# A change to a kernel

A Trainium2 kernel in Tile for eight cores. Each change is traced through the code before it is run; then its result is given, and at the end why.

## The inputs

From the reference program:

~~~python
kernel_name = 'mk_seq_postln_d1_jaxref_r8_e239b9'
~~~

The reference program's inputs, by name, type and shape, before any split over the cores:

~~~text
L0_attn_x: bfloat16 [4, 1024, 128]
L0_attn_W_attn: bfloat16 [384, 128]
L0_attn_b_attn: bfloat16 [384]
L0_attn_W_proj: bfloat16 [128, 128]
L0_attn_b_proj: bfloat16 [128]
L0_ffn_Wr: bfloat16 [128, 8]
L0_ffn_br: bfloat16 [8]
L0_ffn_W1: bfloat16 [8, 128, 512]
L0_ffn_b1: bfloat16 [8, 512]
L0_ffn_W2: bfloat16 [8, 512, 128]
L0_ffn_b2: bfloat16 [8, 128]
~~~

## The kernel

This version passes the check below.

~~~python
import math
from contextlib import ExitStack
import ml_dtypes
import numpy as np
import concourse.bass as bass
import concourse.tile as tile
from concourse import mybir
from concourse.kernels.custom_comms.operand import get_peer_info
from concourse.libnrt import ArmIdentity
F32 = mybir.dt.float32
BF16 = mybir.dt.bfloat16
ALU = mybir.AluOpType
ACTF = mybir.ActivationFunctionType
ENG = mybir.EngineType
PSUM = bass.MemoryType.PSUM
T, C, NH, HD, E, H = 1024, 128, 16, 8, 8, 512
NM = 4
NKB = 8
def input_shard_spec():
    return {"L0_attn_x": (("core_a", "core_b"), None, None)}
def _tables():
    theta = 1.0 / 10000.0 ** (2.0 * np.arange(HD // 2, dtype=np.float32) / HD)
    seq = np.arange(1, T + 1, dtype=np.float32)
    ang = np.einsum("n,d->nd", seq, theta).astype(np.float32)
    ang = np.concatenate([ang, ang], axis=-1)
    f = (np.cos(ang) + np.sin(ang)).astype(np.float32)
    fk = np.tile(f.T, (NH, 1))
    k = np.arange(128)[:, None]
    i = np.arange(64)[None, :]
    tri = np.stack([(2 * i + j >= k) for j in range(2)]).astype(np.float32)
    rmask = np.zeros((128, 4), np.float32)
    for p in range(128):
        rmask[p, (p // HD) % 4] = 1.0
    qpos = np.stack([2 * k + j + 256 * np.arange(NM)[None, :] for j in range(2)]).astype(np.float32)
    return np.ascontiguousarray(fk), tri, rmask, np.eye(128, dtype=np.float32), qpos
def phys_of_rank(arm, r):
    base = arm.logical - arm.logical % 8
    for k in range(128):
        a = ArmIdentity(k, n=128)
        if a.logical == base + r:
            return a.pa
    raise AssertionError
ORDER = (0, 3, 2, 1)
F = ORDER[0]
REST = ((2, 2), (4, 4)) if F == 0 else ((0, 4), (4, 2))
SENDS = (ORDER[:2], ORDER[2:3], ORDER[3:])
LIMIT = 70.0 ** 2 * HD
class Task:
    def __init__(self, eng, dur, fn, deps, prio, acq, rel, ready):
        self.eng, self.dur, self.fn, self.prio, self.acq, self.rel, self.ready = eng, dur, fn, prio, acq, rel, ready
        self.deps = [d for d in deps if d is not None]
        self.start = self.end = self.tok = self.alt = None
        self.whole = self.any = False
class Sched:
    WIN = 0.12
    YS = ("y0", "y1", "y2", "y3", "y4")
    def __init__(self, tokens, free):
        self.tokens = {k: [0.0] * n for k, n in tokens.items()}
        self.free = dict(free)
        self.tasks = []
        self.last = self.gate = None
        self.now = 0.0
    def add(self, eng, dur, fn, deps=(), prio=50.0, acq=(), rel=None, ready=0.0):
        t = Task(eng, dur, fn, deps, prio, acq, rel, ready)
        self.tasks.append(t)
        return t
    def slot(self, t, at=0.0):
        c = []
        for i, k in enumerate(t.acq):
            lo = at
            if k[0] == "y":
                if self.gate.start is None:
                    continue
                lo = max(at, self.gate.end + 0.22)
            if self.tokens[k]:
                c.append((max(min(self.tokens[k]), lo), i, k))
        return min(c) if c else None
    def est(self, t):
        e = max(self.free[t.eng], t.ready)
        if t.whole and len(self.tokens["h"]) < 2:
            return None
        for d in t.deps:
            if d.start is None:
                return None
            e = max(e, d.end + (0.13 if d.eng == t.eng == "DVE" else 0.0 if d.eng == t.eng else 0.3 if d.eng == "Pool" else 0.22))
        if t.acq:
            best = self.slot(t)
            if best is None:
                return None
            e = max(e, best[0])
        return e
    def run(self):
        left = list(self.tasks)
        self.tasks = []
        while left:
            by = {}
            for t in left:
                if t.alt and (t.any or self.gate.start is not None):
                    t.eng, t.dur = min(t.alt, key=lambda a: (self.free[a[0]] if self.free[a[0]] > self.now else self.now) + a[1])
                e = self.est(t)
                if e is not None:
                    by.setdefault(t.eng, []).append((e, t))
            assert by, "no task can run"
            pick = None
            for c in by.values():
                lo = min(e for e, _ in c)
                e, t = min(((e, t) for e, t in c if e <= lo + self.WIN), key=lambda x: (x[1].prio, x[0]))
                if pick is None or e < pick[0]:
                    pick = (e, t)
            e, t = pick
            self.now = max(self.now, e)
            left.remove(t)
            t.start = e
            if t.acq:
                k = self.slot(t, e)[2]
                self.tokens[k].remove(min(self.tokens[k]))
                t.tok = k
            r = t.fn(t)
            t.end = e + (r if isinstance(r, float) else t.dur)
            self.free[t.eng] = t.end
            if t.whole:
                for k in ("PE", "ACT", "DVE", "Pool"):
                    self.free[k] = max(self.free[k], t.end)
            if t.rel is not None:
                self.tokens[t.rel.tok].append(t.end + 0.22)
def kernel(tc, ins, outs):
    nc = tc.nc
    x_in = ins["L0_attn_x"][0]
    out = outs[0]
    fk_np, tri_np, rmask_np, id_np, qpos_np = _tables()
    fk_d = nc.inline_tensor(fk_np, name="fk_tab")
    tri_d = nc.inline_tensor(tri_np.astype(ml_dtypes.bfloat16), name="tri_tab")
    rmask_d = nc.inline_tensor(rmask_np, name="rmask_tab")
    id_d = nc.inline_tensor(id_np, name="id_tab")
    qpos_d = nc.inline_tensor(qpos_np, name="qpos_tab")
    jv = nc.sync.snap(nc.sync.partition_id() & 1)
    with ExitStack() as ctx:
        P = lambda name, bufs=1, **kw: ctx.enter_context(tc.tile_pool(name=name, bufs=bufs, **kw))
        cst = P("cst")
        wk = P("wk", 8)
        pp = P("pp", 18)
        hbp = P("hbp", 4)
        sl = P("sl", 1)
        ps_a = P("ps_a", 1, space=PSUM)
        ps_h = P("ps_h", 2, space=PSUM)
        s_ctx = ctx.enter_context(ExitStack())
        ps_2 = s_ctx.enter_context(tc.tile_pool(name="ps_2", bufs=2, space=PSUM))
        ps_1 = s_ctx.enter_context(tc.tile_pool(name="ps_1", bufs=1, space=PSUM))
        C1 = lambda shape, dt, name: cst.tile(shape, dt, name=name)
        xk = C1([128, NKB, C], BF16, "xk")
        wa = C1([128, 3, C], BF16, "wa")
        xq = C1([128, NM, C], BF16, "xq")
        idf = C1([128, 128], F32, "idf")
        fk = C1([128, T], F32, "fk")
        tri = C1([128, 64], BF16, "tri")
        ba = C1([128, 3], BF16, "ba")
        rmask = C1([128, 4], F32, "rmask")
        bv = C1([128, C], BF16, "bv")
        bp = C1([128, C], BF16, "bp")
        wp = C1([128, C], BF16, "wp")
        wr = C1([128, E], BF16, "wr")
        wr0 = C1([128, E], BF16, "wr0")
        w1 = C1([128, E, H], BF16, "w1")
        w1r = C1([128, E, H], BF16, "w1r")
        w2 = C1([128, E, 4, C], BF16, "w2")
        b2p = C1([128, C], BF16, "b2p")
        xv = x_in.rearrange("(m p two) c -> two p m c", two=2, p=128)
        f0, r0, r1 = 256 * F, 128 * REST[0][0], 128 * (REST[1][0] + REST[1][1])
        nc.sync.dma_start(out=xk[:, 2 * F:2 * F + 2, :], in_=x_in[f0:f0 + 256, :].rearrange("(k p) c -> p k c", p=128))
        nc.scalar.dma_start(out=wa[:], in_=ins["L0_attn_W_attn"].rearrange("(s o) c -> o s c", s=3))
        nc.sync.dma_start(out=fk[:, f0:f0 + 256], in_=fk_d[:, f0:f0 + 256])
        nc.sync.dma_start(out=tri[:], in_=tri_d[bass.ds(jv, 1)].squeeze(0))
        nc.sync.dma_start(out=xk[:, r0 // 128:r1 // 128, :], in_=x_in[r0:r1, :].rearrange("(k p) c -> p k c", p=128))
        nc.sync.dma_start(out=fk[:, r0:r1], in_=fk_d[:, r0:r1])
        nc.sync.dma_start(out=xq[:], in_=xv[bass.ds(jv, 1)].squeeze(0))
        nc.sync.dma_start(out=wp[:], in_=ins["L0_attn_W_proj"][:, :])
        nc.sync.dma_start(out=idf[:], in_=id_d[:, :])
        nc.sync.dma_start(out=w1[0:127], in_=ins["L0_ffn_W1"][:, 0:127, :].rearrange("e d h -> d e h"))
        nc.sync.dma_start(out=w1r[:], in_=ins["L0_ffn_W1"][:, 127, :].partition_broadcast(128))
        nc.sync.dma_start(out=w1[127:128, :, :], in_=ins["L0_ffn_b1"].rearrange("e (o h) -> o e h", o=1))
        nc.sync.dma_start(out=w2[:], in_=ins["L0_ffn_W2"].rearrange("e (p c) d -> p e c d", c=4))
        qpos = C1([128, NM], F32, "qpos")
        nc.sync.dma_start(out=qpos[:], in_=qpos_d[bass.ds(jv, 1)].squeeze(0))
        idb = C1([128, 128], BF16, "idb")
        zz = C1([128, 512], BF16, "zz")
        kTg = C1([128, 4, T], BF16, "kTg")
        vx = C1([128, NKB, NH, HD + 1], BF16, "vx")
        pd = [C1([128, NH, 128], BF16, f"pd{i}") for i in range(2)]
        xTb = [C1([128, C], BF16, f"xTb{m}") for m in range(NM)]
        gT = [C1([128, 128], BF16, f"gT{m}") for m in range(NM)]
        x1T = [C1([128, C], F32, f"x1T{m}") for m in range(NM)]
        mhalf = C1([128, 1], F32, "mhalf")
        eps = C1([128, 1], F32, "eps")
        hm = C1([128, NH], BF16, "hm")
        hone = C1([NH, 1], F32, "hone")
        land = [C1([128, 8, C], BF16, f"land{m}") for m in range(NM)]
        nc.vector.memset(zz[:], 0.0)
        for g in range(4):
            nc.vector.memset(kTg[:, g, f0:f0 + 256], 0.0)
        nc.vector.memset(pd[0][:], 0.0)
        nc.vector.memset(vx[:, 2 * F:2 * F + 2], 1.0)
        nc.gpsimd.memset(idb[:], 1.0)
        nc.gpsimd.memset(hm[:], 1.0)
        nc.gpsimd.memset(hone[:], 1.0)
        nc.gpsimd.affine_select(idb[:], idb[:], [[-1, 128]], ALU.is_equal, 0.0, base=0, channel_multiplier=1)
        with nc.allow_non_contiguous_dma("small bias columns"):
            nc.gpsimd.dma_start(out=ba[:], in_=ins["L0_attn_b_attn"].rearrange("(s o) -> o s", s=3))
        nc.gpsimd.dma_start(out=rmask[:], in_=rmask_d[:, :])
        nc.gpsimd.affine_select(hm[:], hm[:], [[-HD, NH]], ALU.is_ge, 0.0, base=0, channel_multiplier=1)
        nc.gpsimd.affine_select(hm[:], hm[:], [[HD, NH]], ALU.is_ge, 0.0, base=HD - 1, channel_multiplier=-1)
        nc.gpsimd.dma_start(out=bv[:], in_=ins["L0_attn_b_attn"][256:384].partition_broadcast(128))
        nc.gpsimd.dma_start(out=bp[:], in_=ins["L0_attn_b_proj"][:].partition_broadcast(128))
        nc.gpsimd.dma_start(out=wr[0:127], in_=ins["L0_ffn_Wr"][0:127, :])
        nc.gpsimd.dma_start(out=wr0[:], in_=ins["L0_ffn_Wr"][127, :].partition_broadcast(128))
        nc.gpsimd.dma_start(out=wr[127:128], in_=ins["L0_ffn_br"][:].rearrange("(o e) -> o e", o=1))
        nc.scalar.activation(pd[1][:].rearrange("p h q -> p (h q)").rearrange("p (a b) -> p a b", b=512),
                             zz[:].unsqueeze(1).to_broadcast([128, 4, 512]), ACTF.Copy)
        for b0, bn in REST:
            for g in range(4):
                nc.gpsimd.memset(kTg[:, g, 128 * b0:128 * (b0 + bn)], 0.0)
            nc.gpsimd.memset(vx[:, b0:b0 + bn], 1.0)
        nc.gpsimd.memset(b2p[:], 0.0)
        nc.gpsimd.dma_start(out=b2p[0:8, :], in_=ins["L0_ffn_b2"][:, :])
        for t in gT:
            nc.gpsimd.memset(t[:], 0.0)
        for t in xTb + x1T:
            nc.gpsimd.memset(t[96:128], 1.0)
        nc.gpsimd.memset(mhalf[:], -0.5)
        nc.gpsimd.memset(eps[:], 1e-5)
        baf = C1([128, 3], F32, "baf")
        wrf = C1([128, E], F32, "wrf")
        wT = C1([128, 3, C], BF16, "wT")
        wpT = C1([128, C], BF16, "wpT")
        xkT = C1([128, T], BF16, "xkT")
        kT = C1([128, T], BF16, "kT")
        qT = C1([128, 512], BF16, "qT")
        qm = C1([128, NM, 4, 128], BF16, "qm")
        xr = C1([128, NM, C], F32, "xr")
        nc.gpsimd.tensor_tensor(xr[:], xq[:], bp[:].unsqueeze(1).to_broadcast([128, NM, C]), op=ALU.add)
        nc.gpsimd.tensor_copy(wrf[:], wr[:])
        nc.gpsimd.tensor_tensor(wrf[0:127], wr[0:127], wr0[0:127], op=ALU.subtract)
        for t in land:
            nc.gpsimd.memset(t[:], 0.0)
        scale = 1.0 / math.sqrt(HD)
        warm = []
        def warm_up(n, w=512):
            if not warm:
                warm.append(ps_1.tile([128, 512], F32, name="warm", tag="s"))
            for _ in range(n):
                nc.tensor.matmul(warm[0][:, 0:w], zz[:, 0:128], zz[:, 0:w], start=True, stop=True)
        sc = Sched({"h": 2, "s2": 2, "s1": 1, "acc": 1, **{k: 1 for k in Sched.YS}},
                   {"PE": 3.3, "ACT": 3.9, "DVE": 3.0, "Pool": 17.0, "none": 0.0})
        psum = {"h": ps_h, "s2": ps_2, "s1": ps_1, "acc": ps_a}
        add = sc.add
        HY = ("h",) + Sched.YS
        XA, XB = 3.3, 6.0
        def ptile(t, shape, dt, name):
            if t.tok[0] == "y":
                if not psum.get("y"):
                    s_ctx.close()
                    psum["y"] = P("ps_y", 1, space=PSUM)
                t.tile = psum["y"].tile(shape, dt, name=name, tag=t.tok)
                return t.tile
            tag = {"h": "h", "acc": "acc"}.get(t.tok, "s")
            t.tile = psum[t.tok].tile(shape, dt, name=name, tag=tag)
            return t.tile
        def wt_fn(t):
            pt = ptile(t, [128, 3, C], BF16, "pt")
            for k in range(3):
                nc.tensor.transpose(pt[:, k, :], wa[:, k, :], idb[:])
        t_baf = add("DVE", 0.1, lambda t: nc.vector.tensor_copy(baf[:], ba[:]) and None, prio=0, ready=4.0)
        t_wt = add("PE", 0.3, wt_fn, prio=0, acq=("h",), ready=3.4)
        t_w = add("ACT", 0.37, lambda t: nc.scalar.copy(wT[:], t_wt.tile[:]) and None, [t_wt], 0, rel=t_wt)
        t_x, t_k, t_g, t_v, t_q = {}, {}, {}, {}, {}
        for n, ready in ((2, 3.7), (1, 5.2), (1, 6.4)):
            add("PE", 0.33 * n, lambda t, n=n: warm_up(n, 384), [t_wt], 15, ready=ready)
        def keys_T(k0, n, ready, prio):
            def fn(t):
                px = ptile(t, [128, 512], BF16, "px")
                for q in range(n):
                    nc.tensor.transpose(px[:, q * 128:(q + 1) * 128], xk[:, k0 + q, :], idb[:])
            a = add("PE", 0.07 * n, fn, prio=prio, acq=("h",), ready=ready)
            b = add("DVE", 0.07 * n + 0.07, lambda t: nc.vector.tensor_copy(
                xkT[:, k0 * 128:(k0 + n) * 128], a.tile[:, 0:n * 128]) and None, [a], prio, rel=a)
            for q in range(n):
                t_x[k0 + q] = b
        def keys_K(k0, n, prio, ready=0.0):
            w, sl = n * 128, slice(k0 * 128, (k0 + n) * 128)
            def fn(t):
                pk = ptile(t, [128, 512], F32, "pk")
                nc.tensor.matmul(pk[:, 0:w], wT[:, 1, :], xkT[:, sl], start=True, stop=True)
            a = add("PE", 0.066 * n, fn, [t_w] + [t_x[k0 + q] for q in range(n)], prio, acq=("h",))
            b = add("DVE", 0.13 * n + 0.13, lambda t: nc.vector.scalar_tensor_tensor(
                kT[:, sl], a.tile[:, 0:w], baf[:, 1:2], fk[:, sl], op0=ALU.add, op1=ALU.mult) and None,
                [a, t_baf], prio, rel=a, ready=ready)
            def gfn(t, g0):
                for g in (g0, g0 + 1):
                    r = slice(32 * g, 32 * g + 32)
                    nc.vector.tensor_copy(kTg[r, g, sl], kT[r, sl])
            c = [add("DVE", 0.065 * n + 0.14, lambda t, g0=g0: gfn(t, g0), [b], prio + 0.1 * g0) for g0 in (0, 2)]
            for q in range(n):
                t_k[k0 + q], t_g[k0 + q] = b, c
        def keys_V(k0, n, prio):
            def fn(t):
                pv = ptile(t, [128, 4, C], F32, "pv")
                for q in range(n):
                    nc.tensor.matmul(pv[:, q, :], xkT[:, (k0 + q) * 128:(k0 + q + 1) * 128], wT[:, 2, :], start=True, stop=True)
            a = add("PE", 0.068 * n, fn, [t_w] + [t_x[k0 + q] for q in range(n)], prio, acq=("h",))
            b = add("DVE", 0.14 * n + 0.07, lambda t: nc.vector.tensor_tensor(
                vx[:, k0:k0 + n, :, 0:HD],
                a.tile[:, 0:n].rearrange("p k (h d) -> p k h d", h=NH),
                bv[:].rearrange("p (h d) -> p h d", h=NH).unsqueeze(1).to_broadcast([128, n, NH, HD]),
                op=ALU.add) and None, [a], prio, rel=a, ready=5.0)
            for q in range(n):
                t_v[k0 + q] = b
        def queries(m, prio, act=False):
            def fn(t):
                pq = ptile(t, [128, 128], F32, "pq")
                nc.tensor.matmul(pq[:], wT[:, 0, :], xkT[:, bass.ds(jpe + 256 * m, 128, 2)], start=True, stop=True)
            sl = slice(128 * m, 128 * m + 128)
            a = add("PE", 0.07, fn, [t_w, t_x[2 * m], t_x[2 * m + 1]], prio, acq=("h",))
            b = add("DVE", 0.26, lambda t: nc.vector.scalar_tensor_tensor(
                qT[:, sl], a.tile[:], baf[:, 0:1], fk[:, bass.ds(jdv + 256 * m, 128, 2)],
                op0=ALU.add, op1=ALU.mult) and None, [a, t_baf], prio, rel=a)
            def mfn(t, rs):
                for r in rs:
                    if t.eng == "ACT":
                        nc.scalar.activation(qm[:, m, r, :], qT[:, sl], ACTF.Copy, scale=rmask[:, r:r + 1])
                    else:
                        nc.vector.tensor_scalar(qm[:, m, r, :], qT[:, sl], rmask[:, r:r + 1], None, op0=ALU.mult)
            if act:
                t_q[m] = [add("ACT", 0.87, lambda t: mfn(t, (0, 1, 2)), [b], prio), add("DVE", 0.17, lambda t: mfn(t, (3,)), [b], 1.15)]
            else:
                t_q[m] = [add("DVE", 0.65, lambda t: mfn(t, range(4)), [b], prio)]
        keys_T(2 * F, 2, XA, 0)
        queries(F, 0, act=True)
        keys_K(2 * F, 2, 1)
        keys_V(2 * F, 2, 6)
        if F == 0:
            keys_T(4, 4, XB, 2)
            queries(3, 3)
            keys_T(2, 2, XB, 4)
            keys_K(2, 2, 5, ready=7.5)
            keys_V(2, 2, 6.5)
            keys_K(4, 4, 7, ready=7.5)
            keys_V(4, 4, 8)
        else:
            keys_T(0, 4, XB, 2)
            keys_K(0, 4, 3, ready=7.5)
            keys_V(0, 4, 6.5)
            keys_T(4, 2, XB, 7)
            keys_K(4, 2, 7.5)
            keys_V(4, 2, 8)
        for i, m in enumerate(ORDER[1:]):
            if m not in t_q:
                queries(m, 12 + i)
        def wp_fn(t):
            nc.tensor.transpose(ptile(t, [128, C], BF16, "ptp")[:], wp[:], idb[:])
        a = add("PE", 0.07, wp_fn, prio=9, acq=("h",), ready=9.0)
        t_wp = add("DVE", 0.13, lambda t, a=a: nc.vector.tensor_copy(wpT[:], a.tile[:]) and None, [a], 9, rel=a)
        t_w1 = [add("DVE", 0.34, lambda t, e=e: (nc.vector if t.eng == "DVE" else nc.gpsimd).tensor_tensor(
            w1[0:127, e, :], w1[0:127, e, :], w1r[0:127, e, :], op=ALU.subtract) and None, prio=34, ready=17.0)
            for e in range(E)]
        for t in t_w1:
            t.alt, t.any = (("DVE", 0.34), ("Pool", 1.15)), True
        items = []
        for n, m in enumerate(ORDER):
            kbs = [0, 1, 2, 3, 6, 7, 4, 5] if n == 1 and m == 3 else [2 * m, 2 * m + 1] + list(range(2 * m))
            for kb in kbs:
                items += [(n, m, kb, g) for g in ((0, 2) if kb == 2 * m + 1 else range(4))]
        bursts, i = [], 0
        while i < len(items):
            k = (2, 2, 1)[len(bursts) % 3]
            bursts.append(items[i:i + k])
            i += k
        is_half = lambda it: it[2] == 2 * it[1] + 1
        def runs(burst):
            r, k = [], 0
            key = lambda it: (it[0], is_half(it))
            while k < len(burst):
                l = k
                while l < len(burst) and key(burst[l]) == key(burst[k]):
                    l += 1
                r.append((k, l))
                k = l
            return r
        accs, nleft, t_av = {}, {m: 0 for m in ORDER}, {m: [] for m in ORDER}
        prev_s, prev_e, half_av = None, None, {}
        live_s, live_p, live_y = [], [], []
        for i, burst in enumerate(bursts):
            def s_fn(t, burst=burst):
                s = ptile(t, [128, 2 if t.tok == "s2" else 1, 512], F32, "s")
                live_s.append(s)
                for k, (n, m, kb, g) in enumerate(burst):
                    ks = slice(kb * 128, (kb + 1) * 128)
                    if is_half(burst[k]):
                        for gi in range(2):
                            nc.tensor.matmul(s[:, k, 256 * gi:256 * gi + 256].rearrange("p (r q) -> p r q", r=4),
                                             kTg[:, g + gi, ks], qm[:, m, :, 64:128], start=True, stop=True)
                    else:
                        nc.tensor.matmul(s[:, k, :].rearrange("p (r q) -> p r q", r=4), kTg[:, g, ks], qm[:, m, :, :],
                                         start=True, stop=True)
            deps = [prev_s] + [d for it in burst for d in t_g[it[2]][it[3] // 2:(it[3] + is_half(it)) // 2 + 1]] + [d for it in burst for d in t_q[it[1]]]
            ts = prev_s = add("PE", 0.265 * len(burst), s_fn, deps, 20 + i * 0.01, acq=("s1" if i % 3 == 2 else "s2",))
            rr = runs(burst)
            ph = {}
            for ri, (k0, k1) in enumerate(rr):
                n, m, kb, g0 = burst[k0]
                half, nk = is_half(burst[k0]), k1 - k0
                lastrun = ri == len(rr) - 1
                if half:
                    o = pd[n % 2][:, 4 * g0:4 * g0 + 8 * nk, 64:128]
                    def e_fn(t, o=o, ts=ts, k0=k0, k1=k1, lastrun=lastrun):
                        if lastrun:
                            live_s.remove(ts.tile)
                        nc.scalar.activation(o, ts.tile[:, k0:k1, :].rearrange("p k (h q) -> p (k h) q", q=64), ACTF.Exp, scale=scale)
                    te = add("ACT", 0.427 * nk + 0.05, e_fn, [ts, prev_e] + half_av.get((n - 2), []), 20 + i * 0.01, rel=ts if lastrun else None)
                    prev_e = te
                    tm = add("DVE", 0.27 * nk + 0.07, lambda t, o=o, nk=nk: (nc.vector if t.eng == "DVE" else nc.gpsimd).tensor_tensor(
                        o, o, tri[:].unsqueeze(1).to_broadcast([128, 8 * nk, 64]), op=ALU.mult) and None, [te], 4.5 if n == 0 else 18)
                    tm.alt, tm.any = (("DVE", 0.27 * nk + 0.07), ("Pool", 1.02 * nk + 0.09)), True
                    tms = [tm]
                else:
                    def e_fn(t, ts=ts, k0=k0, k1=k1, ph=ph, lastrun=lastrun):
                        if lastrun:
                            live_s.remove(ts.tile)
                        live_p.append((ph, k0, k1))
                        if "p" not in ph:
                            ph["p"] = pp.tile([128, 8, 128], BF16, name="p")
                        nc.scalar.activation(ph["p"][:, 4 * k0:4 * k1, :], ts.tile[:, k0:k1, :].rearrange("p k (r q) -> p (k r) q", r=4),
                                             ACTF.Exp, scale=scale)
                    te = add("ACT", 0.427 * nk + 0.05, e_fn, [ts, prev_e], 20 + i * 0.01, rel=ts if lastrun else None)
                    prev_e = te
                    dk = [k for k in range(k0, k1) if burst[k][2] == 2 * m]
                    tms = [te]
                    if dk:
                        def m_fn(t, ph=ph, dk=dk):
                            o = ph["p"][:, 4 * dk[0]:4 * dk[-1] + 4, 0:64]
                            (nc.vector if t.eng == "DVE" else nc.gpsimd).tensor_tensor(
                                o, o, tri[:].unsqueeze(1).to_broadcast([128, 4 * len(dk), 64]), op=ALU.mult)
                        tms = [add("DVE", 0.135 * len(dk) + 0.09, m_fn, [te], 4.5 if n == 0 else 18)]
                        tms[0].alt, tms[0].any = (("DVE", 0.135 * len(dk) + 0.09), ("Pool", 0.51 * len(dk) + 0.09)), True
                nleft[m] += 1
                def av_fn(t, burst=burst, k0=k0, k1=k1, ph=ph, n=n, m=m, half=half):
                    first = m not in accs
                    if first:
                        accs[m] = ps_a.tile([128, NH, HD + 1], F32, name="acc", tag="acc")
                    nleft[m] -= 1
                    if not half:
                        live_p.remove((ph, k0, k1))
                    for k in range(k0, k1):
                        kb, g = burst[k][2], burst[k][3]
                        for hh in range(8 if half else 4):
                            h = 4 * g + hh
                            nc.tensor.matmul(accs[m][:, h, :], pd[n % 2][:, h, :] if half else ph["p"][:, 4 * k + hh, :], vx[:, kb, h, :],
                                             start=(first and k == k0 and hh == 0), stop=nleft[m] == 0, skip_group_check=True)
                ta = add("PE", 0.025 * nk * (8 if half else 4), av_fn,
                         tms + [t_v[burst[k][2]] for k in range(k0, k1)] + t_av[m][:1], 25 + i * 0.01,
                         acq=() if t_av[m] else ("acc",))
                t_av[m].append(ta)
                if half:
                    half_av.setdefault(n, []).append(ta)
        W = lambda shape, dt, name: wk.tile(shape, dt, name=name)
        gd = {}
        def sq_task(name, src, n):
            gd[name] = C1([128, n], BF16, name)
            return add("DVE", n * 0.00055 + 0.07, lambda t: nc.vector.tensor_tensor(gd[name][:], src[:], src[:], op=ALU.mult) and None,
                       list(t_k.values()) if n == T else sum(t_q.values(), []), 2.5)
        def max_task(name, c, o, nb, dep):
            def n_fn(t):
                nc.tensor.matmul(ptile(t, [NH, 512], F32, "nr")[:], hm[:], gd[name][:, 512 * c:512 * c + 512], start=True, stop=True)
            a = add("PE", 0.3, n_fn, [dep], 2.5, acq=("h",))
            return add("DVE", 0.6, lambda t: nc.vector.tensor_reduce(
                o, a.tile[:].rearrange("p (b n) -> p b n", b=nb), mybir.AxisListType.X, ALU.max) and None, [a], 2.5, rel=a)
        kn = C1([NH, NKB], F32, "kn")
        qn = C1([NH, NKB], F32, "qn")
        gfl = C1([1, 1], F32, "gfl")
        tk, tq = sq_task("ksq", kT, T), sq_task("qsq", qT, 512)
        gm = [max_task("ksq", 0, kn[:, 0:4], 4, tk), max_task("ksq", 1, kn[:, 4:8], 4, tk), max_task("qsq", 0, qn[:], 8, tq)]
        def pr_fn(t):
            kc, pr = W([NH, NKB], F32, "kc"), W([NH, NKB], F32, "pr")
            nc.vector.tensor_tensor_scan(kc[:], kn[:], kn[:], 0.0, ALU.max, ALU.max)
            nc.vector.tensor_tensor(pr[:], kc[:], qn[:], op=ALU.mult)
            gd["f"] = W([NH, 1], F32, "gf")
            nc.vector.tensor_scalar(pr[:], pr[:], LIMIT, None, op0=ALU.is_gt, op1=ALU.add, accum_out=gd["f"][:])
        def bd_fn(t):
            nc.tensor.matmul(ptile(t, [1, 1], F32, "bd")[:], gd["f"][:], hone[:], start=True, stop=True)
        a = add("DVE", 0.4, pr_fn, gm, 2.5)
        t_bd = add("PE", 0.1, bd_fn, [a], 2.5, acq=("h",))
        t_fl = add("DVE", 0.1, lambda t: nc.vector.tensor_copy(gfl[:], t_bd.tile[:]) and None, [t_bd], 2.5, rel=t_bd)
        def slow_attention():
            S1 = lambda shape, dt, name: sl.tile(shape, dt, name=name)
            kidx = S1([128, T], F32, "kidx")
            nc.gpsimd.iota(kidx[:], [[1, T]], base=0, channel_multiplier=0, allow_small_or_imprecise_dtypes=True)
            ys = S1([128, NM, NH, HD], BF16, "ys")
            with tc.For_i(0, NH, 1) as h:
                for m in range(NM):
                    n = 2 * m + 2
                    w = n * 128
                    qh = S1([128, 128], BF16, "qh")
                    nc.vector.tensor_scalar(qh[:], qT[:, 128 * m:128 * m + 128], hm[:, bass.ds(h, 1)], None, op0=ALU.mult)
                    s = S1([128, T], F32, "ss")
                    nc.vector.tensor_scalar(s[:, 0:w], kidx[:, 0:w], qpos[:, m:m + 1], -1e38, op0=ALU.is_gt, op1=ALU.mult)
                    for c in range(0, w, 512):
                        cw = min(512, w - c)
                        sp = ps_h.tile([128, 512], F32, name="sp", tag="h")
                        nc.tensor.matmul(sp[:, 0:cw], qh[:], kT[:, c:c + cw], start=True, stop=True)
                        nc.vector.tensor_tensor(s[:, c:c + cw], s[:, c:c + cw], sp[:, 0:cw], op=ALU.add)
                    nb = S1([128, 1], F32, "nb")
                    nc.vector.tensor_reduce(nb[:], s[:, 0:w], mybir.AxisListType.X, ALU.max)
                    nc.vector.tensor_scalar(nb[:], nb[:], -scale, None, op0=ALU.mult)
                    pe = S1([128, T], BF16, "pe")
                    den = S1([128, 1], F32, "den")
                    nc.scalar.activation(pe[:, 0:w], s[:, 0:w], ACTF.Exp, bias=nb[:], scale=scale, accum_out=den[:])
                    tp = ps_h.tile([128, NKB, 128], BF16, name="tp", tag="h")
                    for k in range(n):
                        nc.tensor.transpose(tp[:, k, :], pe[:, 128 * k:128 * k + 128], idb[:])
                    pT = S1([128, NKB, 128], BF16, "pT")
                    nc.vector.tensor_copy(pT[:, 0:n], tp[:, 0:n])
                    ya = ps_h.tile([128, 1, HD], F32, name="ya", tag="h")
                    for k in range(n):
                        nc.tensor.matmul(ya[:, 0, :], pT[:, k, :], vx[:, k, bass.ds(h, 1), 0:HD].squeeze(1), start=k == 0, stop=k == n - 1)
                    nc.vector.reciprocal(den[:], den[:])
                    nc.vector.tensor_scalar(ys[:, m, bass.ds(h, 1), :], ya[:], den[:], None, op0=ALU.mult)
            for m in range(NM):
                yt = ps_h.tile([128, 128], BF16, name="yt", tag="h")
                nc.tensor.transpose(yt[:], ys[:, m].rearrange("p h d -> p (h d)"), idb[:])
                yS = S1([128, 128], BF16, "yS")
                nc.vector.tensor_copy(yS[:], yt[:])
                zs = ps_h.tile([128, C], F32, name="zs", tag="h")
                nc.tensor.matmul(zs[:], yS[:], wpT[:], start=True, stop=True)
                nc.vector.tensor_tensor(xr[:, m, :], xr[:, m, :], zs[:], op=ALU.add)
            nc.vector.memset(vx[:, :, :, 0:HD], 0.0)
            nc.vector.memset(qm[:], 0.0)
            for t in pd:
                nc.vector.memset(t[:, :, 64:128], 0.0)
            for s in live_s:
                nc.vector.memset(s[:], 0.0)
            for ph, k0, k1 in live_p:
                nc.vector.memset(ph["p"][:, 4 * k0:4 * k1, :], 0.0)
            done = [m for m, _ in live_y]
            for m, acc in accs.items():
                if m not in done:
                    nc.vector.memset(acc[:, :, 0:HD], 0.0)
                    nc.vector.memset(acc[:, :, HD:HD + 1], 1.0)
            for _, y in live_y:
                nc.vector.memset(y[:], 0.0)
        def guard_fn(t):
            flag = nc.values_load(gfl[:].bitcast(mybir.dt.int32))
            with tc.If(flag != 0, preferred_fallthrough_block=False):
                slow_attention()
        t_guard = add("PE", 0.9, guard_fn, [t_fl, t_wp] + list(t_v.values()), 2.5, ready=16.0)
        t_guard.whole = True
        s_last = prev_s
        exs = []
        t_fin = {}
        def post(n, m):
            d = {}
            cp = 10 + n * 0.1 if n < NM - 1 else 9.0
            final, late = n == NM - 1, n >= NM - 2
            def y_fn(t):
                rec = W([128, NH, 1], F32, "rec")
                nc.vector.reciprocal(rec[:], accs[m][:, :, HD:HD + 1])
                d["y"] = W([128, NH, HD], BF16, "y")
                live_y.append((m, d["y"]))
                nc.vector.tensor_tensor(d["y"][:], accs[m][:, :, 0:HD], rec[:].to_broadcast([128, NH, HD]), op=ALU.mult)
            ty = add("DVE", 0.5, y_fn, t_av[m], cp, rel=t_av[m][0])
            if not final:
                t_av[ORDER[n + 1]][0].deps.append(ty)
            def yp_fn(t):
                nc.tensor.transpose(ptile(t, [128, 128], BF16, "yp")[:], d["y"][:].rearrange("p h d -> p (h d)"), idb[:])
            a = add("PE", 0.07, yp_fn, [ty, t_guard], cp, acq=("h",))
            def yT_fn(t, a=a):
                d["yT"] = W([128, 128], BF16, "yT")
                nc.vector.tensor_copy(d["yT"][:], a.tile[:])
            b = add("DVE", 0.13, yT_fn, [a], cp, rel=a)
            def zp_fn(t):
                nc.tensor.matmul(ptile(t, [128, C], F32, "zp")[:], d["yT"][:], wpT[:], start=True, stop=True)
            a = add("PE", 0.07, zp_fn, [b, t_wp], cp, acq=HY)
            def z_fn(t, a=a):
                d["z"] = W([128, C], F32, "z")
                nc.vector.tensor_tensor(d["z"][:], a.tile[:], xr[:, m, :], op=ALU.add)
            b = add("DVE", 0.2, z_fn, [a], cp, rel=a)
            def st_fn(key, zk):
                def fn(t):
                    st = W([128, 6], F32, "st")
                    nc.vector.bn_stats(st[:], d[zk][:])
                    d["mv" + key] = W([128, 2], F32, "mv")
                    nc.vector.bn_aggr(d["mv" + key][:], st[:])
                    if key == "1" or not late:
                        d["ve"] = W([128, 1], F32, "ve")
                        nc.vector.tensor_scalar(d["ve"][:], d["mv" + key][:, 1:2], 1e-5, None, op0=ALU.add)
                return fn
            def pow_fn(t):
                d["rs"] = W([128, 1], F32, "rs")
                nc.gpsimd.tensor_tensor(d["rs"][:], d["ve"][:], mhalf[:], op=ALU.pow)
            b = add("DVE", 0.6, st_fn("1", "z"), [b], cp)
            b = add("Pool", 0.51, pow_fn, [b], cp)
            def x1_fn(t):
                d["x1"] = W([128, C], F32, "x1")
                nc.vector.tensor_scalar(d["x1"][:], d["z"][:], d["mv1"][:, 0:1], d["rs"][:], op0=ALU.subtract, op1=ALU.mult)
            tx1 = add("DVE", 0.26, x1_fn, [b], cp)
            def xp_fn(t):
                nc.tensor.transpose(ptile(t, [128, C], F32, "xp")[:], d["x1"][:], idf[:])
            a = add("PE", 0.14, xp_fn, [tx1], cp, acq=HY)
            cpy = lambda t, o, i: (nc.scalar.copy if t.eng == "ACT" else nc.vector.tensor_copy)(o, i) and None
            txT = add("DVE", 0.2, lambda t, a=a: cpy(t, xTb[m][0:127], a.tile[0:127]), [a], cp)
            b = add("DVE", 0.2, lambda t, a=a: cpy(t, x1T[m][0:127], a.tile[0:127]), [a, txT], cp + 0.02, rel=a)
            txT.alt = b.alt = (("DVE", 0.2), ("ACT", 0.19))
            def lp_fn(t):
                nc.tensor.matmul(ptile(t, [128, E], F32, "lp")[:], x1T[m][:], wrf[:], start=True, stop=True)
            a = add("PE", 0.15, lp_fn, [b], cp, acq=HY)
            def mx_fn(t, a=a):
                d["lg"] = W([128, E], F32, "lg")
                nc.vector.tensor_copy(d["lg"][:], a.tile[:])
                d["top"] = W([128, 8], F32, "top")
                nc.vector.max(d["top"][:], d["lg"][:])
                d["nm"] = W([128, 1], F32, "nm")
                nc.vector.tensor_scalar(d["nm"][:], d["top"][:, 0:1], -1.0, None, op0=ALU.mult)
            b = add("DVE", 0.48, mx_fn, [a], cp, rel=a)
            def ex_fn(t, a=a):
                d["ex"] = W([128, E], F32, "ex")
                nc.scalar.activation(d["ex"][:], d["lg"][:], ACTF.Exp, bias=d["nm"][:])
            b = add("ACT", 0.15, ex_fn, [b], cp)
            exs.append(b)
            def em_fn(t, a=a):
                em, sm = W([128, E], F32, "em"), W([128, 1], F32, "sm")
                nc.vector.scalar_tensor_tensor(em[:], d["lg"][:], d["top"][:, 1:2], d["ex"][:], op0=ALU.is_ge, op1=ALU.mult, accum_out=sm[:])
                nc.vector.reciprocal(sm[:], sm[:])
                d["g"] = W([128, E], F32, "g")
                nc.vector.tensor_scalar(d["g"][:], em[:], sm[:], None, op0=ALU.mult)
            tg = add("DVE", 0.4, em_fn, [b], cp + 0.02)
            def gt_fn(t):
                nc.tensor.transpose(ptile(t, [8, 128], F32, "gtp")[:], d["g"][:], idf[:])
            ag = add("PE", 0.14, gt_fn, [tg], 23, acq=HY)
            tgt = add("DVE", 0.2, lambda t: cpy(t, gT[m][0:8, :], ag.tile[:]), [ag], 17, rel=ag)
            tgt.alt = (("DVE", 0.2), ("ACT", 0.19))
            def b2_fn(t):
                nc.tensor.matmul(ptile(t, [128, C], F32, "b2g")[:], gT[m][:], b2p[:], start=True, stop=True)
            ab = add("PE", 0.07, b2_fn, [tgt], 23, acq=HY)
            def xb_fn(t):
                d["xb"] = W([128, C], F32, "xb")
                nc.vector.tensor_tensor(d["xb"][:], ab.tile[:], d["x1"][:], op=ALU.add)
            tg = add("DVE", 0.2, xb_fn, [ab], 16, rel=ab)
            trel = []
            for e in range(E):
                def hid_fn(t, e=e):
                    if "hbs" not in d:
                        d["hbs"] = hbp.tile([128, E, 4, 128], BF16, name="hbs")
                    hp = ptile(t, [128, 4, 128], F32, "hp")
                    for c in range(4):
                        nc.tensor.matmul(hp[:, c, :], w1[:, e, :].rearrange("p (q c) -> p c q", c=4)[:, c, :], xTb[m][:], start=True, stop=True)
                a = add("PE", 0.27, hid_fn, [txT, t_w1[e]], 40 + n, acq=HY)
                def relu_fn(t, a=a, e=e):
                    if t.eng == "ACT":
                        nc.scalar.activation(d["hbs"][:, e], a.tile[:], ACTF.Relu)
                    else:
                        nc.vector.tensor_scalar(d["hbs"][:, e], a.tile[:], 0.0, None, op0=ALU.max)
                b = add("DVE", 0.6, relu_fn, [a], 35 + n, rel=a)
                b.alt = (("DVE", 0.6), ("ACT", 0.48))
                trel.append(b)
            b = tg
            for es in ((0, 1, 2), (3, 4, 5), (6, 7)) if final else ((0, 1, 2, 3), (4, 5, 6, 7)):
                tmo = prev = None
                for e in es:
                    def out_fn(t, e=e, es=es):
                        if e == es[0]:
                            d["mo"] = {**d.get("mo", {}), es[0]: ptile(t, [128, 4, C], F32, "mo")}
                        mo = d["mo"][es[0]][:, e - es[0], :]
                        for c in range(4):
                            nc.tensor.matmul(mo, d["hbs"][:, e, c, :], w2[:, e, c, :], start=c == 0, stop=c == 3)
                    prev = add("PE", 0.27, out_fn, [trel[k] for k in es] + [prev], 24 + n * 0.1, acq=() if tmo else HY, ready=19.5)
                    tmo = tmo or prev
                for e in es:
                    def acc_fn(t, e=e, es=es):
                        if e == 0:
                            d["z2"] = W([128, C], F32, "z2")
                        nc.vector.scalar_tensor_tensor(d["z2"][:], d["mo"][es[0]][:, e - es[0], :], d["g"][:, e:e + 1],
                                                       d["z2" if e else "xb"][:], op0=ALU.mult, op1=ALU.add)
                    b = add("DVE", 0.26, acc_fn, [b, prev], 9.5 if final else 16, rel=tmo if e == es[-1] else None)
            b = add("DVE", 0.5 if late else 0.6, st_fn("2", "z2"), [b], 9)
            if not late:
                b = add("Pool", 0.51, pow_fn, [b], 9.5)
            else:
                def sd_fn(t):
                    d["sd"] = W([128, 1], F32, "sd")
                    nc.scalar.activation(d["sd"][:], d["mv2"][:, 1:2], ACTF.Sqrt, bias=eps[:])
                b = add("ACT", 0.2, sd_fn, [b, sq[0]], 9)
                def rc_fn(t):
                    d["rs"] = W([128, 1], F32, "rs")
                    nc.vector.reciprocal(d["rs"][:], d["sd"][:])
                b = add("DVE", 0.07, rc_fn, [b], 9)
            t_fin[m] = add("DVE", 0.26, lambda t: nc.vector.tensor_scalar(
                land[m][:, 0, :], d["z2"][:], d["mv2"][:, 0:1], d["rs"][:], op0=ALU.subtract, op1=ALU.mult) and None, [b], 9)
        def sq_fn(t):
            sd0 = W([128, 1], F32, "sd0")
            nc.scalar.activation(sd0[:], eps[:], ACTF.Sqrt)
        sq = [add("ACT", 1.4, sq_fn, prio=37.5)]
        for n, m in enumerate(ORDER):
            post(n, m)
        sq[0].deps = list(exs)
        sc.last, sc.gate = s_last, prev_e
        coll = tc.collective(replica_groups=[list(range(8))], shared_outs=[t[:, 1:8, :] for t in land], sems=len(SENDS))
        ov = out.rearrange("b (m p j) c -> m p b (j c)", m=NM, j=2)
        with coll as cc:
            with tc.manual_schedule(engines={ENG.PE, ENG.Activation, ENG.DVE, ENG.Pool}):
                jpe = nc.tensor.snap(nc.tensor.partition_id() & 1)
                jdv = nc.vector.snap(nc.vector.partition_id() & 1)
                warm_up(4)
                sc.run()
                print("predicted", {k: round(v + 8.6, 1) for k, v in sc.free.items()}, "last exp", prev_e.end + 8.6)
            for recv, ms in zip(cc.sems, SENDS):
                for arm in tc.SwitchCoreId([ENG.Pool], n=128):
                    r = arm.logical % 8
                    tgt = phys_of_rank(arm, 0)
                    if r:
                        info = get_peer_info(arm.pa, tgt)
                        for m in ms:
                            cc.remote_dma(land[m][:, r, :], land[m][:, 0, :], remote_sem=recv,
                                          pid=info.peer_pid, routing_id=info.peer_routing_id,
                                          dma_engine_mask=info.peer_dma_mask)
                    else:
                        if ms is SENDS[0]:
                            cc.wait_entry_barrier(synchronizes=[t[:, 1:8, :] for t in land])
                        tot = sum(bin(get_peer_info(phys_of_rank(arm, s), arm.pa).peer_dma_mask).count("1") for s in range(1, 8))
                        cc.wait_inc(recv, tot * len(ms), acquire=[land[m][:, 1:8, :] for m in ms])
                for m in ms:
                    nc.sync.dma_start(out=ov[m], in_=land[m][:].rearrange("p (b j) c -> p b (j c)", j=2))
~~~

## The check

Each version is built for the chip and then run in the instruction-level simulator with its race detector on. The run must end, and the outputs must be finite and agree with the reference within bounds. A version can fail by a data race, a semaphore race, a deadlock, NaN or inf, wrong values, a read of memory that it has not written, or a refusal by the build. The simulator fills memory that was never written with NaN and refuses most reads of bytes that still belong to an earlier tile. Tile gives a tile its slot at its first write; tiles of one tag take their slots in the order in which the code first writes them, while other ready work may be reordered; a deadlock over slots is found when the kernel is built. The race detector takes semaphore waits and drains, with what follows from them, as order. Queue order serves between TensorE's matmuls and transposes, except in the row-tile case below; on another engine it does not order a compute instruction's write after an earlier compute instruction's read, whatever the distance. It also counts as data races, when nothing orders them, two engines on one PSUM bank and 32-partition quadrant, reads included; two matmuls from different row tiles of one tiling mode into one bank and quadrant; and two Pool instructions in which different Q7 cores both read or both write the same 16 partitions, the cores being counted from each operand's start partition. A wait on an engine's compute instruction covers its earlier compute instructions. Most reads of SBUF or PSUM bytes last written under another tensor's name are refused, padding included.

## Change 1, to the kernel above

~~~diff
--- before.py
+++ after.py
@@ -45,6 +45,34 @@
 REST = ((2, 2), (4, 4)) if F == 0 else ((0, 4), (4, 2))
 SENDS = (ORDER[:2], ORDER[2:3], ORDER[3:])
 LIMIT = 70.0 ** 2 * HD
+PRIO = (
+    121, -46.5, -7.6, 203.5, -34.3, 115.3, 79, -57.1, -56.9, 65.6, 37.5, -102.8, 108.7, 45, -26.7, 2.8, 151.5, 121.7,
+    -83.3, 114.1, -53.4, -51, -141.2, -79.2, -34.8, -102.2, -9.4, -0.7, 31, -4.6, 20.2, 49.3, 118.2, -168, -17.4,
+    76.7, -35.9, 69.2, -53.3, -8, 73.8, 271.1, -86.2, -64.5, 134.5, -31.7, -57.1, 109.7, 30, 151.7, 84.7, -80.1, 17,
+    101, -58.2, -40.4, 3.8, 4.3, 89.5, 9.7, 115.3, -23.7, 71.9, -25.9, -45.6, 34.4, 116, -76.6, 78.8, -33.1, -114.6,
+    -0.3, -32, 110.2, 117.4, -12.2, 205.1, 37.7, 12.2, 44.5, -10.9, -52.2, 25.6, 181, 36.9, 34, 57.8, -191.2, 9.7,
+    -199.8, -85.6, -37.3, -63.8, -28.2, 89.3, 105.2, 50.9, 61.3, 34.8, -80.2, -60.4, 75, 44, 17.7, 96.4, -15.9,
+    -142.8, 181.7, -127.3, -49.2, 71.3, 91.7, -134.2, -152.9, 21.3, 81.1, -28.9, 85.9, -36.4, 78.3, -117.5, 83, 168.3,
+    -74.8, 114.5, -101.2, 97.7, 90.4, -132.9, -87.2, -34.8, -99.9, 76.1, -220.9, 135, -138.2, -41.9, 43.3, 121, 155.4,
+    58.6, 101.9, 14.7, 98.7, 58.3, 83.4, 3.1, -99.4, 12.9, 166.4, 58, 73.7, 226.6, -3.6, 4, -86, 55.9, -22.5, -62,
+    119.1, -64.4, -107.1, 19.6, 29.6, -27.8, 43.5, 110.5, 70.2, 80.5, -44.9, 117.3, -61, -81.4, -58.8, 19.3, -110.7,
+    -105.8, 42.1, -59.7, 31.4, -76.9, -158, -10, -37.9, 55, 153.9, 36, 84.4, 208.5, -63.3, -49.4, 133.6, 79.3, 162.2,
+    69, 110.5, -118.5, 36.8, -46.6, -162.3, 60.9, -20.5, 81, 24.7, -35.9, 90.5, 18.6, -124, 13.7, 121.7, 18.1, 52.1,
+    -28.9, 38.1, 92, -43.6, 42.7, -29.9, 103.1, -82.8, 38.9, -34.3, -82.8, -56.7, 20, -253.5, -85, 56.7, 63.1, 183.1,
+    89.1, -158.6, 185.6, -237.4, 110, 53.7, 17.7, -21.8, -83.2, -86.5, -38.4, -178.6, 94.7, -22.7, 27.5, 9.9, -24.7,
+    -107.8, 84.3, 22.5, 227.2, 33.7, 47.5, 17.8, 120.5, 17.8, -110.7, -2.4, -215.4, -29.1, -28.6, 129.2, 144.1, -5.5,
+    -188.5, -84.2, -3.9, -67.9, -94.8, 12.3, 15.3, -55.6, -45.1, 13.9, -79.1, 172.8, 31.3, -138.2, -72.2, -31, 79,
+    99.5, 54.7, -82.1, -35.9, 53.2, 92.3, -169.5, 143.7, 37, -194.5, -49.3, -28.7, -96.8, 1.8, 38.7, -22.5, 8.8,
+    -53.9, 35.6, 132.5, 40.8, 25.6, 42.6, -32.8, 45.7, -47.6, 47.1, -55.4, 47, 3.1, -26.6, -39, -64.2, -43.3, 1.7,
+    -43.8, 77.7, 91.4, -11.4, -35.4, 5, 6.4, 104, -115.1, -146.9, 79.1, -80.2, 195.2, 40.2, -20.8, -6.6, 114.9, -28.8,
+    -40.3, 18.5, -44.9, 3.6, -40.5, 82.4, -52.9, -109.5, 5.1, -20.7, 149.3, -74.9, -6.1, -57.6, 112.5, 57.5, -29.2,
+    47.8, -21.5, -9.1, 16.4, 52.2, 50.3, 76.9, -13.3, 72, 64.4, 7.7, 21.4, -48, 36.7, 70.6, -59.4, 25.9, -51.6,
+    -109.3, -25.6, -36.4, -124.1, 37, -97.1, -2.9, 28.9, -0.3, -100.1, 66.1, -33.8, -14.8, 96, 165.5, 9.9, 17.7,
+    -50.1, -125.6, 17.2, 75.3, 8.3, 55.3, 137.8, -74, 125.6, -102.7, 6.3, -50.4, 115.3, -41.6, 83.8, 115.6, -23.8,
+    84.2, -16, -159.9, 114.4, 9.9, 91.6, -24.4, 115.9, -75, 35.2, -48.9, 77, 198.5, 129.3, 55.5, 126.6, -67.7, -18.2,
+    60.4, 17, 7.1, -91.9, 65.2, -49.3, -10.1, -116.9, -43.3, 45.3, -152.5, -60.3, -44.1, 109.4, 50.5, -14.1, -154.3,
+    -50.6, 57.2,
+)
 class Task:
     def __init__(self, eng, dur, fn, deps, prio, acq, rel, ready):
         self.eng, self.dur, self.fn, self.prio, self.acq, self.rel, self.ready = eng, dur, fn, prio, acq, rel, ready
@@ -90,6 +118,8 @@
             e = max(e, best[0])
         return e
     def run(self):
+        for t, p in zip(self.tasks, PRIO, strict=True):
+            t.prio = p
         left = list(self.tasks)
         self.tasks = []
         while left:
@@ -273,7 +303,7 @@
         t_w = add("ACT", 0.37, lambda t: nc.scalar.copy(wT[:], t_wt.tile[:]) and None, [t_wt], 0, rel=t_wt)
         t_x, t_k, t_g, t_v, t_q = {}, {}, {}, {}, {}
         for n, ready in ((2, 3.7), (1, 5.2), (1, 6.4)):
-            add("PE", 0.33 * n, lambda t, n=n: warm_up(n, 384), [t_wt], 15, ready=ready)
+            add("PE", 0.33 * n, lambda t, n=n: warm_up(n, 384), [t_wt], 22, ready=ready)
         def keys_T(k0, n, ready, prio):
             def fn(t):
                 px = ptile(t, [128, 512], BF16, "px")
~~~

### Trace

1. Hunks, in order.
   - `PRIO` adds a table of numbers. It names no buffer.
   - `zip(self.tasks, PRIO, strict=True)` overwrites every task's `prio` in `add` order. This can reorder all of PE, ACT, DVE and Pool under `manual_schedule`, and so the first writes in tags `h`, `s`, `acc`, `p` and the `y` banks.
   - The warm-up tasks' `prio` goes from 15 to 22. They write `warm[0]`, tag `"s"` of `ps_1` (bufs=1, one bank).

2. Does the table length match? A strict zip raises otherwise.
   - Tasks before the bursts: 0 to 52, that is 53.
   - Items: 6+30+22+14 = 72, cut 2,2,1, which gives 43 bursts.
   - Mixed bursts split at items 6, 26, 28, 36 and 58, so there are 48 runs. Masks: 6 half runs and 11 diagonal runs.
   - Burst tasks: 43+96+17 = 156. Guard chain: 2+6+3+1 = 12. `sq`: 1.
   - `post`: 54+54+55+55 = 218. Total 53+156+12+1+218 = 440.
   - The rows of `PRIO` run 18, 17, 18, 18, 18, 17, 17, 17, 19, 17, 18, 18, 18, 17, 17, 17, 17, 18, 18, 17, 18, 17, 17, 18, 17, 2, which sum to 440. The zip closes.

3. The 22 in the last hunk is dead, because `t.prio = p` overwrites it. The warm-ups are tasks 3, 4 and 5 and get 203.5, -34.3 and 115.3.

4. Which data orders rested only on priority?
   - Scores carry deps on `t_g` and `t_q`. Products carry `tms`, `t_v`, and `t_av[m][:1]` for the `start` flag.
   - The accumulator is passed on by `t_av[ORDER[n + 1]][0].deps.append(ty)`.
   - `pd` reuse is held by `half_av.get((n - 2), [])`.
   - In `post`, `d[...]` names are made in tasks that their readers depend on, and `prev` chains the output matmuls so that `e == es[0]` comes first.
   - `h`, `s2`, `s1`, `acc` and `y` are guarded by tokens, appended only when the last reader is emitted. Read-before-write closes.

5. Among the tiles without tokens are `wk`, `hbp`, `pp` and `warm`. With 8 slots, `wk` names are written at most 8 times (`st`, `mv`, `rs`: 2 for each of 4 posts). `hbs` is written 4 times in 4 slots. Both close. `pp` has 18 slots for 40 tiles; that depends on the schedule and is left behind `warm`.

6. `warm[0]` is made at `warm_up(4)`, before `sc.run()`, and occupies the only `"s"` slot of `ps_1`. Bursts with `i % 3 == 2` take `psum["s1"].tile(..., tag="s")`, the same slot. The `s1` token starts free at 0.0 and knows nothing of `warm`. The warm-up tasks depend only on `t_wt`, and the bursts do not depend on the warm-ups. Question: do all three warm-ups come before burst 2's scores (task 61, prio -23.7)? With 15 against 20 or more they were preferred; now it must be computed.

7. Opening of the schedule.
   - PE: `keys_T` (79) could start at 3.3, `t_wt` (-46.5) at 3.4, within `WIN`, so `t_wt` runs 3.4–3.7. `keys_T` runs 3.7–3.84. Nothing else is near, so warm 0 runs 3.84–4.50.
   - ACT: `t_w` 3.92–4.29. DVE: key copy 4.06–4.27, `baf` 4.27–4.37.
   - PE: query matmul 4.51–4.58, key matmul 4.58–4.712. No `h` token remains for V.
   - DVE: query result 4.80–5.06 (the key result at 4.932 falls outside 4.92), key result 5.06–5.45, `qm` row 3 5.45–5.62, `kTg` halves 5.62–5.89 and 5.89–6.16, V result 6.16–6.51. ACT: `qm` rows 5.28–6.15.
   - PE: warm 1 (-34.3) 5.20–5.53, V matmul 5.53–5.67.

8. From 6.0 on PE, with warm 2 available from 6.4 at prio 115.3.
   - 6.00–6.28: `keys_T(4,4)`, -83.3, with the token freed at 5.67. The other token is held until 6.73.
   - Burst 0's scores: `qm` ends 6.15, plus 0.22, so e = 6.37. Warm 2's e = 6.4 is inside the window. 101 < 115.3, so the scores run 6.37–6.90.
   - At 6.90: `keys_T(2,2)` (-79.2), burst 1 (4.3), warm 2 (115.3). `keys_T` runs to 7.04.
   - At 7.04: the query matmul for m=3 can start at 7.08 (copy 6.51–6.86, token 7.08), prio -53.4, inside 7.16. It runs 7.08–7.15.
   - At 7.15: burst 1 (4.3) beats warm 2. It runs 7.15–7.68 on the second `s2` token.
   - At 7.68: burst 2 has e = 7.68 (`prev_s` on the same engine, `s1` free, key groups and `qm` long done), prio -23.7. Warm 2 at 115.3 loses again.

   Burst 2 is therefore emitted on PE before warm 2. Warm 2 never met a gap longer than 0.12 between 6.4 and 7.68.

9. Consequence for the slot. Burst 2's first matmul is the first write of a new `"s"` tile in `ps_1`, so it needs `warm`'s only slot. That slot is released after all accesses of `warm`, and the last is `nc.tensor.matmul(warm[0][:, 0:w], ...)` of warm 2, later on the same PE order that `manual_schedule` fixes. Burst 2 waits for warm 2's completion, and warm 2 stands behind burst 2. That is a cycle within one engine; the Trainium skill's page on TensorE states that matmuls start and complete in program order. A slot deadlock is found at the build.

10. Could a small error in step 7 save it? Once warm 2 is ready, burst 0 wins for any e up to 6.52, and bursts 1 and 2 then follow with lower numbers and the same engine free. Only an idle stretch of PE above 0.12 before burst 2 would admit warm 2, and none appears. The finding stands.

11. Other places. The `y` banks open only when `self.gate.start` is set, after every score tile has been written; five banks replace 4+1. The guard waits for two free `h` tokens and for `t_v`, `t_wp` and the flag; its live lists are updated as each task is emitted, so they are consistent. Mask work moved to Pool starts at partition 0, in SBUF. No earlier fault is seen.

12. Weighing. The table fits and the explicit dependencies hold the data order. The warm-up tile's slot was protected by priority alone, and task 5's 115.3 removes that protection. The expected failure is a slot deadlock at build time in `ps_1`, the same on every run because the order is computed in Python.

Verdict before the run: it deadlocks (chance of passing: 4 in 100).

### Result

The version deadlocked.

~~~text
concourse.bass_interp.DeadlockException: Deadlock detected!
Tile s_315 (needed by I-316, InstMatmult from kernel.py::428) is waiting for a slot of tag 's' (without tag= or offset=, a tile's tag is its name) of pool 'ps_1' (bufs=1); all of that tag's slots are held by warm_258.
If the tiles on a line above must be live at the same time, raise bufs= for their tag or give some of them another tag.
Core 0, ins I-317, InstMatmult from kernel.py::428 deadlocked waiting for instruction I-316, InstMatmult from kernel.py::428 to start in instruction I-317
Core 0, ins I-325, InstMatmult from kernel.py::321 deadlocked waiting for instruction I-317, InstMatmult from kernel.py::428 to start in instruction I-325
Core 0, ins I-327, InstMatmult from kernel.py::337 deadlocked waiting for instruction I-325, InstMatmult from kernel.py::321 to start in instruction I-327
Core 0, ins I-328, InstMatmult from kernel.py::337 deadlocked waiting for instruction I-327, InstMatmult from kernel.py::337 to start in instruction I-328
Core 0, ins I-328, InstMatmult from kernel.py::337 deadlocked waiting for instruction I-325, InstMatmult from kernel.py::321 to start in instruction I-328
Core 0, ins I-329, InstMatmult from kernel.py::280 deadlocked waiting for instruction I-328, InstMatmult from kernel.py::337 to start in instruction I-329
Core 0, ins I-332, InstMatmult from kernel.py::428 deadlocked waiting for instruction I-329, InstMatmult from kernel.py::280 to start in instruction I-332
Core 0, ins I-333, InstMatmult from kernel.py::428 deadlocked waiting for instruction I-332, InstMatmult from kernel.py::428 to start in instruction I-333
Core 0, ins I-334, InstMatmult from kernel.py::431 deadlocked waiting for instruction I-333, InstMatmult from kernel.py::428 to start in instruction I-334
Core 0, ins I-334, InstMatmult from kernel.py::431 deadlocked waiting for instruction I-332, InstMatmult from kernels/tile_own_d
~~~

## Trying a fix

Steps 6, 8 and 9 found it: `s_315` is burst 2's tile, `warm_258` holds the only `ps_1` slot, and I-329 is warm 2, queued behind I-316. Burst 2 needs dependencies on all warm-ups. `pp` has the same slip, 18 slots without tokens, so its tiles get tokens too.

~~~diff
--- before.py
+++ after.py
@@ -279,5 +279,5 @@
             for _ in range(n):
                 nc.tensor.matmul(warm[0][:, 0:w], zz[:, 0:128], zz[:, 0:w], start=True, stop=True)
-        sc = Sched({"h": 2, "s2": 2, "s1": 1, "acc": 1, **{k: 1 for k in Sched.YS}},
+        sc = Sched({"h": 2, "s2": 2, "s1": 1, "acc": 1, "p": 18, **{k: 1 for k in Sched.YS}},
                    {"PE": 3.3, "ACT": 3.9, "DVE": 3.0, "Pool": 17.0, "none": 0.0})
         psum = {"h": ps_h, "s2": ps_2, "s1": ps_1, "acc": ps_a}
@@ -303,6 +303,6 @@
         t_w = add("ACT", 0.37, lambda t: nc.scalar.copy(wT[:], t_wt.tile[:]) and None, [t_wt], 0, rel=t_wt)
         t_x, t_k, t_g, t_v, t_q = {}, {}, {}, {}, {}
-        for n, ready in ((2, 3.7), (1, 5.2), (1, 6.4)):
-            add("PE", 0.33 * n, lambda t, n=n: warm_up(n, 384), [t_wt], 22, ready=ready)
+        t_warm = [add("PE", 0.33 * n, lambda t, n=n: warm_up(n, 384), [t_wt], 22, ready=ready)
+                  for n, ready in ((2, 3.7), (1, 5.2), (1, 6.4))]
         def keys_T(k0, n, ready, prio):
             def fn(t):
@@ -432,4 +432,6 @@
                                          start=True, stop=True)
             deps = [prev_s] + [d for it in burst for d in t_g[it[2]][it[3] // 2:(it[3] + is_half(it)) // 2 + 1]] + [d for it in burst for d in t_q[it[1]]]
+            if i == 2:
+                deps += t_warm
             ts = prev_s = add("PE", 0.265 * len(burst), s_fn, deps, 20 + i * 0.01, acq=("s1" if i % 3 == 2 else "s2",))
             rr = runs(burst)
@@ -458,7 +460,10 @@
                         if "p" not in ph:
                             ph["p"] = pp.tile([128, 8, 128], BF16, name="p")
+                            ph["t"] = t
                         nc.scalar.activation(ph["p"][:, 4 * k0:4 * k1, :], ts.tile[:, k0:k1, :].rearrange("p k (r q) -> p (k r) q", r=4),
                                              ACTF.Exp, scale=scale)
-                    te = add("ACT", 0.427 * nk + 0.05, e_fn, [ts, prev_e], 20 + i * 0.01, rel=ts if lastrun else None)
+                    te = add("ACT", 0.427 * nk + 0.05, e_fn, [ts, prev_e], 20 + i * 0.01,
+                             acq=() if ph else ("p",), rel=ts if lastrun else None)
+                    ph["n"] = ph.get("n", 0) + 1
                     prev_e = te
                     dk = [k for k in range(k0, k1) if burst[k][2] == 2 * m]
@@ -479,4 +484,7 @@
                     if not half:
                         live_p.remove((ph, k0, k1))
+                        ph["n"] -= 1
+                        if ph["n"] == 0:
+                            t.rel = ph["t"]
                     for k in range(k0, k1):
                         kb, g = burst[k][2], burst[k][3]
~~~

Burst 2 can no longer be emitted before warm 2, whose only dependency is `t_wt`, so the cycle is gone. The `p` token keeps at most 18 tiles live; its holders' products depend only on earlier exponentials, masks, values and the accumulator, so the scheduler cannot run dry. No task is added, so 440 still matches. What remains is a fault of the reordered program that the deadlock hid. Chance of passing: 80 in 100.

The patched version passed the check.

The run confirms that the build orders the program and its outputs pass; the patched version was not run on a chip. The dependency cures the fault. "Burst 2 needs dependencies on all warm-ups" is too wide for this order: the first two already precede it, and only warm 2 came behind. The `pp` tokens were not tested alone, so their need is not proven. The dependency gives up nothing usable, since a warm-up emitted after burst 2 could only deadlock. The tokens add one restriction: the first exponential that writes a `p` tile now waits for a free `p` token.

## Why change 1 failed

The deciding rule, from Tile's slot order and the message, is that a slot is freed only after the old tile's last access, so every access of that tile has to be issued before the next tile's first write on the same fixed engine order. In the kernel before the change, the warm-ups' priority of 15 against the bursts' 20 and up, together with the estimated start times, kept them before burst 2; no token or dependency did.

On a chip. The build stops while the instructions are being ordered, so no program exists and nothing reaches a chip.

The trace in hindsight. The forecast was right. Step 8 decided it and holds: 101, 4.3 and -23.7 each beat 115.3. The order of the instructions in the message agrees with it. Recounts hold: 72 items, 43 bursts, 48 runs, 440 tasks. The build got past the strict zip, which settles step 2. Step 5 left the `pp` slots open, 18 for 40 tiles. The patched version bounds them with tokens, so its pass does not show whether that doubt would have bitten without them; the failing order was not run that far.

To carry over. When a change replaces the priorities of a hand-ordered schedule, list each tile whose slot a later tile of the same tag will take without a token or dependency to order the two, and work out whether its last access still comes before the next tile's first write.
